# A change to a kernel

A Trainium2 kernel in raw Bass. Each change is traced through the code before it is run; then its result is given, and at the end why.

## The inputs

From the reference program:

~~~python
kernel_name = 'mk_xattn_seq_d2_seqx_r4_68b0c5'
~~~

The reference program's inputs, by name, type and shape:

~~~text
x: float32 [32, 128, 1024]
ctx_4096: float32 [32, 128, 1024]
L0_xattn_wq_rgb: float32 [128, 128]
L0_xattn_wk_rgb: float32 [128, 128]
L0_xattn_wv_rgb: float32 [128, 128]
L0_xattn_wq_point: float32 [128, 128]
L0_xattn_wk_point: float32 [128, 128]
L0_xattn_wv_point: float32 [128, 128]
L0_xattn_proj_r2p: float32 [128, 128]
L0_xattn_proj_p2r: float32 [128, 128]
L1_xattn_Wq: float32 [128, 128]
L1_xattn_bq: float32 [128]
L1_xattn_Wk: float32 [128, 128]
L1_xattn_bk: float32 [128]
L1_xattn_Wv: float32 [128, 128]
L1_xattn_bv: float32 [128]
L1_xattn_Wo: float32 [128, 128]
L1_xattn_bo: float32 [128]
L1_xattn_gn_w: float32 [128]
L1_xattn_gn_b: float32 [128]
~~~

## The kernel

This version passes the check below. Parts that the changes do not touch are left out, as marked.

~~~python
import concourse.bass as bass
from concourse import mybir
from concourse.alu_op_type import AluOpType as ALU
from contextlib import ExitStack
B, C, N, H = 32, 128, 1024, 8
EPS = 1e-5
PAIRS = B // 2
CH = N // C
HC = CH // 2
HALF = N // 2
QUADS = 4
H64 = C // 2
W32 = 32
TB = 4
PIECES = 4
# ... lines 16 to 19 left out
def cross_attention_pair_kernel(nc, x, y, weights, vectors, quad_rows, consts, out):
# ... lines 21 to 24 left out
    with ctx:
        def sb(name, shape, dt=f32):
            return ctx.enter_context(nc.sbuf_tensor(name, shape, dt))
        def pb(name, shape):
            return ctx.enter_context(nc.psum_tensor(name, shape, f32))
        def sem(name):
            return ctx.enter_context(nc.semaphore(name))
# ... lines 32 to 37 left out
        ident = cst[:, 0:C]
# ... lines 39 to 41 left out
        zero_eps = cst[:, k0:k0 + 4]
# ... lines 43 to 50 left out
        raw = [sb(f"raw{n}", [C, 2, N]) for n in range(4)]
        y_blocks = [sb(f"y_blocks{n}", [C, QUADS, N // QUADS]) for n in range(4)]
# ... lines 53 to 58 left out
        sk = sb("sk", [C, 2, C])
        smax = sb("smax", [C, 6])
        ssum = sb("ssum", [C, 6])
        sinv = sb("sinv", [C, 6])
# ... lines 63 to 69 stand in the diff
        cshift = [sb(f"cshift{n}", [C, 2]) for n in range(2)]
        pq_hi = [sb(f"pq_hi{n}", [C, 2, 2, C], f32r) for n in range(2)]
# ... lines 72 to 81 stand in the diff
        nscale = sb("nscale", [C, 2])
        nbias = sb("nbias", [C, 2])
        res = [sb(f"res{n}", [C, N]) for n in range(4)]
        tpx = [pb(f"tpx{n}", [C, HC, C]) for n in range(2)]
        gacc = pb("gacc", [C, HALF])
        mid = pb("mid", [C, 2, HALF])
        mid0, mid1 = mid[:, 0, :], mid[:, 1, :]
        stat = pb("stat", [C, HALF])
# ... lines 90 to 98 stand in the diff
        y_in = [sem(f"y_in{n}") for n in range(4)]
        blocks_in = [sem(f"blocks_in{n}") for n in range(4)]
        x_half_in = [sem(f"x_half_in{n}") for n in range(2)]
        y_half_in = [sem(f"y_half_in{n}") for n in range(2)]
        stored = [sem(f"stored{n}") for n in range(4)]
        prepared = sem("prepared")
        attn_zero = sem("attn_zero")
# ... lines 106 to 112 stand in the diff
        gram_ready = sem("gram_ready")
        u12_done = sem("u12_done")
        u3_done = sem("u3_done")
        u12_ready = sem("u12_ready")
# ... lines 117 to 139 left out
        split_hi = sem("split_hi")
        split_lo = sem("split_lo")
        o_done = sem("o_done")
        o_out = sem("o_out")
# ... lines 144 to 153 stand in the diff
        norm_ready = sem("norm_ready")
        normed = sem("normed")
        last_normed = sem("last_normed")
        def steps(eng, step):
# ... lines 158 to 164 left out
        BOTH = slice(0, 2)
        block = ctx.enter_context(nc.Block())
        @block.sync
        def _(sp):
            def load_x(h, n):
                sp.dma_start(raw[n][:, 0, :], x[4 * h + n]).then_inc(x_in[n], 16)
            def load_y(h, n):
                sp.dma_start(raw[n][:, 1, :], y[4 * h + n]).then_inc(y_in[n], 16)
            def load_blocks(h, n):
                blocks = y[4 * h + n].rearrange("(i c) (a m) -> i a c m", c=W32, a=QUADS)
                for i in range(QUADS):
                    sp.dma_start(y_blocks[n][:, i, :], blocks[i]).then_inc(blocks_in[n], 16)
            sp.dma_start(cst[:, :], consts).then_inc(consts_in, 16)
            for i in range(2):
                cols = slice(HALF * i, HALF * (i + 1))
                sp.dma_start(raw[0][:, 0, cols], x[0][:, cols]).then_inc(x_half_in[i], 16)
                sp.dma_start(raw[0][:, 1, cols], y[0][:, cols]).then_inc(y_half_in[i], 16)
            load_x(0, 1)
            load_y(0, 1)
            sp.dma_start(vec[:, :], vectors).then_inc(weights_in, 16)
            sp.dma_start(quad[:, :, :], quad_rows).then_inc(weights_in, 16)
            sp.dma_start(wt[:, :, :], weights).then_inc(weights_in, 16)
# ... lines 187 to 198 stand in the diff
                sp.wait_ge(split_lo, 2 * n + 2)
# ... lines 200 to 215 stand in the diff
                    if b == 1:
                        sp.wait_ge(last_normed, 2)
# ... lines 218 to 229 stand in the diff
                step(i, 0, True, True, True)
                step(i, 1, True, True, True)
            last = PAIRS // 2 - 1
            step(last, 0, True, True, True, refill=False)
            step(last, 1, True, True, True, refill=False)
            step(last + 1, 0, False, True, True)
            step(last + 1, 1, False, False, True)
            for n in range(4):
                sp.wait_ge(stored[n], 16 * (B // 4 + 1))
        @block.tensor
        def _(pe):
# ... lines 241 to 246 stand in the diff
            pe.wait_ge(ones_set, TB)
            def x_transpose(h, u, b, i):
                slot = 2 * u + b
                n = 2 * (4 * h + slot) + i
                if i == 0:
                    pe.wait_ge(x_in[slot], 16 * (h + 1))
                pe.wait_ge(xt_ready, n - 1)
                chunks = raw[slot][:, 0, :].rearrange("c (r m) -> c m r", m=CH)
# ... lines 255 to 281 stand in the diff
                if begin == 0 and end == CH:
                    pe.wait_ge(xt_ready, 2 * n + 2)
                    pe.wait_ge(yt_ready, 2 * n + 2)
                elif begin % HC == 0:
                    pe.wait_ge(xt_ready, 2 * n + begin // HC + 1)
                    pe.wait_ge(yt_ready, 2 * n + begin // HC + 1)
                if begin == 0 and not (isinstance(n, int) and n < 1):
                    pe.wait_ge(gram_ready, n)
                for c in range(begin, end):
                    mm = pe.matmul(gacc[:, 0:2 * C + 1], t[slot][:, c, C:2 * C], t[slot][:, c, :],
                                   start=(c == 0), stop=(c == CH - 1))
                if end == CH:
                    mm.then_inc(gram_done, 1)
            def out_half(h, u, b, half, last=False):
                bank = o_last[b][half] if last else oacc[half]
                slot = 2 * u + b
# ... lines 298 to 305 left out
                cols = slice(half * HALF, (half + 1) * HALF)
# ... lines 307 to 312 left out
                for s in range(2):
                    mm = pe.matmul(bank[:, :], pq_lo[u][:, b, s, :], xy_hi[slot][:, s, cols],
                                   start=False, stop=(s == 1))
                mm.then_inc(o_done, 1)
            def group_moments(p, bs=BOTH):
                pe.wait_ge(mom_ready, p + 1 + bs.start)
                pe.matmul(stat_mb[:, :, bs], mean_w, mom[:, :, bs], start=True, stop=True).then_inc(stat_done, 1)
            def u_products(p):
# ... lines 321 to 327 left out
                for a in range(2):
                    dst = mid0[:, a * 2 * C:(a + 1) * 2 * C]
                    mm = pe.matmul(dst, gram[:, a, 0:C], wt[:, 0:2, :], start=True, stop=True)
                mm.then_inc(u12_done, 1)
                for a in range(2):
                    mm = pe.matmul(mid1[:, a * C:(a + 1) * C], gram[:, a, C:2 * C], w("kT"), start=True, stop=True)
                mm.then_inc(u3_done, 1)
            def scores(p):
# ... lines 336 to 351 left out
                for j in range(4):
                    q = slice(W32 * j, W32 * (j + 1))
                    s3 = mid0[q, 4 * W32:6 * W32]
                    mm = pe.matmul(s3, w("bq_rows")[:, q], sk[:, :, q], start=False, stop=True)
                mm.then_inc(scores_done, 1)
            def z_operands(p):
                pe.wait_ge(attn_ready, p + 1)
            def z_products(p):
                for s in range(3):
                    for r in range(2):
                        i, a, name = ((0, s, "vp"), (1, s, "vr"))[r] if s < 2 else (2, r, "oT")
                        for g in range(2):
                            k = g ^ r
                            rows, cols = slice(H64 * g, H64 * (g + 1)), slice(H64 * k, H64 * (k + 1))
                            mm = pe.matmul(mid[cols, g, s * C:(s + 1) * C], attn[rows, 2 * i + a, :], w(name)[rows, :],
                                           start=True, stop=True, tile_position=(H64 * g, H64 * k))
                mm.then_inc(z_done, 1)
            def m_products(p, last):
# ... lines 370 to 372 left out
                pe.matmul(mid1[:, 0:2 * C], w("ppT"), z[:, 0, 0:2, :], start=True, stop=True)
                pe.matmul(mid1[:, 2 * C:4 * C], w_rot[:, 0, :], z[:, 1, 0:2, :], start=True, stop=True).then_inc(m12_done, 1)
                pe.matmul(mid0[:, 0:C], w("v"), z[:, 0, 2, :], start=True, stop=True)
                pe.matmul(mid0[:, C:2 * C], w_rot[:, 1, :], z[:, 1, 2, :], start=True, stop=True).then_inc(m3_done, 1)
                pe.wait_ge(abv_ready, p + 1)
                pe.matmul(mid0[:, 2 * C:2 * C + 2], w("oT"), abv[:, :], start=True, stop=True)\
                    .then_inc(wo_abv_done, 1)
            def pq_products(p):
                pe.wait_ge(n_ready, p + 1)
                for a in range(2):
                    for s in range(2):
                        k = 2 * a + s
                        mm = pe.matmul(mid1[:, k * C:(k + 1) * C], nmat[:, 1 - s, a, :], nmat[:, 2, a, :],
                                       start=True, stop=True)
                mm.then_inc(pq_done, 1)
# ... lines 388 to 445 stand in the diff
                    out_half(h - 1, u, 1, 1, True)
                    group_moments(p - 2, slice(1, 2))
            steps(pe, step)
        @block.scalar
        def _(act):
            def xt_out(h, u, b, i):
                slot = 2 * u + b
                n = 4 * h + slot
                act.wait_ge(x_transposed, 2 * n + i + 1)
                if i == 0 and not (isinstance(n, int) and n < TB):
                    act.wait_ge(gram_done, n - TB + 1)
                act.activation(t[slot][:, HC * i:HC * (i + 1), 0:C], tpx[i][:, :, :], ACT.Copy)\
                    .then_inc(xt_ready, 1)
            def keys_times_sums(p):
                if isinstance(p, int) and p < 1:
# ... lines 461 to 464 left out
                for a in range(2):
                    last = act.activation(sk[:, a, :], w("kT"), ACT.Copy, scale=gram[:, a, 2 * C:2 * C + 1])
                last.then_inc(sk_ready, 1)
            def norm_scale(p):
# ... lines 469 to 476 left out
            def u12_out(p):
                act.wait_ge(u12_done, p + 1)
                act.activation(u12[:, :, :, :], mid0[:, :], ACT.Copy).then_inc(u12_ready, 1)
            def exponent(p):
                act.wait_ge(shifted, p + 1)
                act.activation(probs[:, :, :], sc[:, :, :], ACT.Exp).then_inc(exp_ready, 1)
            def z_out_last(p):
                act.wait_ge(z_done, p + 1)
                bank = mid[:, 0, 0:3 * C].rearrange("p (s c) -> p s c", c=C)
                act.activation(z[0:H64, 0, :, :], bank[0:H64, :, :], ACT.Copy)
                act.activation(z[H64:C, 1, :, :], bank[H64:C, :, :], ACT.Copy).then_inc(z_ready, 1)
            def z_out(p):
                act.wait_ge(z_done, p + 1)
                act.activation(z[0:H64, :, :, :], mid[0:H64, :, 0:3 * C].rearrange("p r (s c) -> p r s c", c=C), ACT.Copy)
                act.activation(z[H64:C, :, :, :], mid[H64:C, ::-1, 0:3 * C].rearrange("p r (s c) -> p r s c", c=C),
                               ACT.Copy).then_inc(z_ready, 1)
            def pq_high(p, parity):
                act.wait_ge(pq_done, p + 1)
                act.activation(pq_hi[parity][:, :, :, :], mid1[:, :], ACT.Copy).then_inc(pqhi_ready, 1)
            def gram_out(p, b):
                n = 2 * p + b
                act.wait_ge(gram_done, n + 1)
                if b == 0 and not (isinstance(p, int) and p < 1):
                    act.wait_ge(u3_done, p)
                    act.wait_ge(u3_ready, p)
                    act.wait_ge(sk_ready, p)
                act.activation(gram[:, b, :], gacc[:, 0:2 * C + 1], ACT.Copy).then_inc(gram_ready, 1)
            def split_high(h, u, b, s, back):
                slot = 2 * u + b
# ... lines 506 to 513 left out
            def out_to_sbuf(h, u, b, half):
                n = 4 * h + 2 * u + b
                act.wait_ge(o_done, 2 * n + half + 1)
                if half == 0:
                    act.wait_ge(stored[2 * u + b], 16 * (h + 1))
                act.activation(res[2 * u + b][:, half * HALF:(half + 1) * HALF], oacc[half][:, :], ACT.Copy)\
                    .then_inc(o_out, 1)
            def normalise_last(h, u, b, halves):
                act.wait_ge(norm_ready, 2 * h + u + 2 + b)
                act.wait_ge(stored[2 * u + b], 16 * (h + 1))
                for half in halves:
                    last = act.activation(res[2 * u + b][:, half * HALF:(half + 1) * HALF], o_last[b][half][:, :],
                                          ACT.Identity, bias=nbias[:, b:b + 1], scale=nscale[:, b:b + 1])
                last.then_inc(normed, 1)
            def normalise(h, u, b):
# ... lines 529 to 534 stand in the diff
                    xt_out(h, u, 0, 0)
                    xt_out(h, u, 0, 1)
                    split_high(h, u, 0, 0, back)
                    xt_out(h, u, 1, 0)
                    split_high(h, u, 0, 1, back)
# ... lines 540 to 602 stand in the diff
        @block.vector
        def _(dve):
            dve.memset(warm[:, :], 0.0).then_inc(warm_set, 1)
            dve.memset(attn[:, :, :], 0.0).then_inc(attn_zero, 1)
# ... lines 607 to 609 left out
            dve.memset(gate[:, 2:3], 0.0).then_inc(normed, 2)
            dve.memset(gate[:, 8:9], 0.0).then_inc(x_in[0], 16)
            dve.memset(gate[:, 9:10], 0.0).then_inc(y_in[0], 16)
            dve.memset(gate[:, 7:8], 0.0).then_inc(norm_ready, 1)
            for n in range(4):
                dve.memset(gate[:, 3 + n:4 + n], 0.0).then_inc(stored[n], 16)
            dve.wait_ge(attn_zero, 1)
            def prepare():
# ... lines 618 to 620 left out
                dve.tensor_scalar(w("qpT"), w("qpT"), s0, None, ALU.mult).then_inc(prepared, 1)
                dve.tensor_scalar(w("qrT"), w("qrT"), s0, None, ALU.mult).then_inc(prepared, 1)
                dve.tensor_scalar(w("qT"), w("qT"), s1, None, ALU.mult).then_inc(prepared, 1)
                dve.tensor_scalar(w("bq_rows"), w("bq_rows"), s1, None, ALU.mult).then_inc(prepared, 1)
                dve.tensor_scalar(nbq[:, :], col("bq"), s1 * N, None, ALU.mult).then_inc(prepared, 1)
                dve.tensor_copy(mask6[:, 0:4, :], other_head.unsqueeze(1).broadcast_to([C, 4, W32]))
                dve.wait_ge(prepared, 5)
                for a in range(2):
                    last = dve.scalar_tensor_tensor(out=mask6[:, 4 + a, :], in0=bk32, scalar=nbq[:, :],
# ... lines 630 to 644 stand in the diff
                dst = t[slot][:, HC * i:HC * (i + 1), C:2 * C].rearrange("p m (i c) -> p m i c", c=W32)
                dve.transpose(dst, blocks[:, HC * i:HC * (i + 1)]).then_inc(yt_ready, 1)
            def pq_low(p, parity):
                dve.wait_ge(pqhi_ready, p + 1)
                dve.tensor_tensor(pq_lo[parity][:, :, :, :].rearrange("p a s c -> p (a s c)"), mid1[:, :],
                                  pq_hi[parity][:, :, :, :].rearrange("p a s c -> p (a s c)").bitcast(f32),
                                  ALU.subtract).then_inc(pqlo_ready, 1)
            def half_stats(h, u, b, half):
                n = 4 * h + 2 * u + b
                dve.wait_ge(o_out, 2 * n + half + 3)
                dve.bn_stats(hstat[:, b, half, :], res[2 * u + b][:, half * HALF:(half + 1) * HALF])\
                    .then_inc(hstat_ready, 1)
# ... lines 657 to 659 left out
            def half_moments(p, bs=BOTH):
                dve.wait_ge(hstat_ready, 4 * p + 2 * bs.stop)
                dve.memset(gate[:, 0:1], 0.0)
                for b in range(bs.start, bs.stop):
                    dve.bn_aggr(pstat[:, b, :], hstat[:, b, :, :]).then_inc(pstat_ready, 1)
            def partition_moments(p, u, bs=BOTH):
# ... lines 666 to 694 stand in the diff
                    dve.wait_ge(normed, 2 * p + 1)
                    dve.wait_ge(last_normed, 1)
                dve.tensor_scalar(nscale[:, b:b + 1], rstd[:, b:b + 1], col("gn_w"), None, ALU.mult)\
                    .then_inc(nscale_ready, 1)
                dve.wait_ge(nscale_ready, p + 1 + b)
                dve.scalar_tensor_tensor(out=nbias[:, b:b + 1], in0=cmu[:, b:b + 1], scalar=nscale[:, b:b + 1],
                                         in1=col("gn_b"), op0=ALU.mult, op1=ALU.add).then_inc(norm_ready, 1)
            def z_out_last(p):
                dve.wait_ge(z_done, p + 1)
                bank = mid[:, 1, 0:3 * C].rearrange("p (s c) -> p s c", c=C)
                dve.tensor_copy(z[0:H64, 1, :, :], bank[0:H64, :, :])
                dve.tensor_copy(z[H64:C, 0, :, :], bank[H64:C, :, :]).then_inc(z_bank1_ready, 1)
            def normalise_last(h, u, b, half):
                dve.wait_ge(norm_ready, 2 * h + u + 2 + b)
                dve.wait_ge(stored[2 * u + b], 16 * (h + 1))
                dve.tensor_scalar(res[2 * u + b][:, half * HALF:(half + 1) * HALF], o_last[b][half][:, :],
                                  nscale[:, b:b + 1], nbias[:, b:b + 1], ALU.mult, ALU.add).then_inc(last_normed, 1)
            def normalise(h, u, b):
                dve.wait_ge(norm_ready, 2 * h + u + 2)
                dve.tensor_scalar(res[2 * u + b][:, :], res[2 * u + b][:, :], nscale[:, b:b + 1], nbias[:, b:b + 1],
                                  ALU.mult, ALU.add).then_inc(last_normed, 1)
            def u3_out(p):
                dve.wait_ge(u3_done, p + 1)
                for a in range(2):
                    last = dve.scalar_tensor_tensor(out=u3[:, a, :], in0=w("bk_rows"),
                                                    scalar=gram[:, a, 2 * C:2 * C + 1],
                                                    in1=mid1[:, a * C:(a + 1) * C], op0=ALU.mult, op1=ALU.add)
                last.then_inc(u3_ready, 1)
            def shift_scores(p):
                dve.wait_ge(scores_done, p + 1)
                dve.tensor_tensor(sc[:, :, :], sc[:, :, :], mask6[:, :, :], ALU.add).then_inc(masked, 1)
                dve.wait_ge(masked, p + 1)
                dve.tensor_reduce(smax[:, :], sc[:, :, :], AX.X, ALU.max).then_inc(max_ready, 1)
                dve.wait_ge(max_ready, p + 1)
                dve.tensor_tensor(sc[:, :, :], sc[:, :, :], smax[:, :].unsqueeze(2).broadcast_to([C, 6, W32]),
                                  ALU.subtract).then_inc(shifted, 1)
            def softmax_out(p):
# ... lines 732 to 742 left out
                for j in range(QUADS):
                    q = slice(W32 * j, W32 * (j + 1))
                    half = slice(W32 * (j % 2), W32 * (j % 2 + 1))
                    last = dve.tensor_tensor(attn[q, :, half], probs[q, :, :],
# ... lines 747 to 750 left out
            def n12_out(p):
                dve.wait_ge(m12_done, p + 1)
                dve.tensor_tensor(nmat[:, 0:2, :, :].rearrange("p i a c -> p (i a) c"),
                                  mid1[:, :].rearrange("p (i c) -> p i c", c=C),
                                  ident.unsqueeze(1).broadcast_to([C, 4, C]), ALU.add)
            def n3_out(p):
                dve.wait_ge(m3_done, p + 1)
                dve.wait_ge(wo_abv_done, p + 1)
                dve.tensor_tensor(nmat[:, 2, :, :], mid0[:, 0:2 * C].rearrange("p (i c) -> p i c", c=C),
                                  ident.unsqueeze(1).broadcast_to([C, 2, C]), ALU.add).then_inc(n_ready, 1)
            def c_out(p, parity):
                dve.wait_ge(wo_abv_done, p + 1)
                dve.tensor_scalar(cshift[parity][:, :], mid0[:, 2 * C:2 * C + 2], col("bo"), None, ALU.add)\
                    .then_inc(c_ready, 1)
            def step(h, u, front, middle, back):
                p = 2 * h + u
# ... lines 767 to 829 stand in the diff
        @block.gpsimd
        def _(pool):
            pool.wait_ge(consts_in, 16)
            def split_low(h, u, b, s):
                slot = 2 * u + b
                pool.wait_ge(split_hi, 2 * (4 * h + slot) + s + 1)
                for c in range(PIECES):
                    cols = slice(c * N // PIECES, (c + 1) * N // PIECES)
                    piece = pool.tensor_tensor(xy_lo[slot][:, s, cols], raw[slot][:, s, cols],
                                               xy_hi[slot][:, s, cols].bitcast(f32), ALU.subtract)
                piece.then_inc(split_lo, 1)
            def deviation(p, bs=BOTH):
                pool.wait_ge(var_ready, p + 1 + bs.start)
                pool.tensor_tensor(rstd[:, bs], var[:, bs], neg_half[:, bs], ALU.pow).then_inc(rstd_ready, 1)
# ... lines 844 to 889 left out
~~~

## The check

Each version is built for the chip and then run in the instruction-level simulator with its race detector on. The run must end, and the outputs must be finite and agree with the reference within bounds. A version can fail by a data race, a semaphore race, a deadlock, NaN or inf, wrong values, a read of memory that it has not written, or a refusal by the build. The simulator fills memory that was never written with NaN and refuses most reads of bytes that still belong to an earlier tile. The race detector takes semaphore waits and drains, with what follows from them, as order. Queue order serves between TensorE's matmuls and transposes, except in the row-tile case below; on another engine it does not order a compute instruction's write after an earlier compute instruction's read, whatever the distance. It also counts as data races, when nothing orders them, two engines on one PSUM bank and 32-partition quadrant, reads included; two matmuls from different row tiles of one tiling mode into one bank and quadrant; and two Pool instructions in which different Q7 cores both read or both write the same 16 partitions, the cores being counted from each operand's start partition. A wait on an engine's compute instruction covers its earlier compute instructions. Most reads of SBUF or PSUM bytes last written under another tensor's name are refused, padding included.

## Change 1, to the kernel above

~~~diff
--- before.py
+++ after.py
@@ -63,7 +63,10 @@
         attn = sb("attn", [C, 6, H64])
         warm = sb("warm", [C, 4 * C])
         abv_m = sb("abv_m", [C, 2, W32])
-        abv_s = sb("abv_s", [C, 2])
+        square = sb("square", [C, 2])
+        gmean = sb("gmean", [C, 2])
+        gsquare = sb("gsquare", [C, 2])
+        gvar = sb("gvar", [C, 2])
         abv = sb("abv", [C, 2])
         z = sb("z", [C, 2, 3, C])
         nmat = sb("nmat", [C, 3, 2, C])
@@ -72,10 +75,7 @@
         pq_lo = [sb(f"pq_lo{n}", [C, 2, 2, C], f32r) for n in range(2)]
         gate = sb("gate", [1, 10])
         hstat = sb("hstat", [C, 2, 2, 6])
-        pstat = sb("pstat", [C, 2, 2])
         mom = sb("mom", [C, 2, 2])
-        gmom = sb("gmom", [C, 2, 2])
-        neg_var = sb("neg_var", [C, 2])
         var = sb("var", [C, 2])
         rstd = sb("rstd", [C, 2])
         cmu = sb("cmu", [C, 2])
@@ -90,9 +90,11 @@
         sc = mid0[:, 0:6 * W32].rearrange("p (i c) -> p i c", c=W32)
         probs = mid0[:, 6 * W32:12 * W32].rearrange("p (i c) -> p i c", c=W32)
         stat_mb = stat[:, 0:4].rearrange("p (m b) -> p m b", b=2)
+        pstat = stat[:, 8:12].rearrange("p (b m) -> p b m", m=2)
+        mean_s, abv_s = stat[:, 16:18], stat[:, 32:34]
         oacc = [pb(f"oacc{n}", [C, HALF]) for n in range(2)]
         o_last = [oacc, [gacc, mid1]]
-        y_first = [oacc, [mid0, mid1]]
+        y_early = [oacc, [mid0, mid1], oacc, oacc]
         consts_in = sem("consts_in")
         weights_in = sem("weights_in")
         x_in = [sem(f"x_in{n}") for n in range(4)]
@@ -106,7 +108,7 @@
         warm_set = sem("warm_set")
         ones_set = sem("ones_set")
         x_transposed = sem("x_transposed")
-        y_first_done = sem("y_first_done")
+        y_early_done = sem("y_early_done")
         xt_ready = sem("xt_ready")
         yt_ready = sem("yt_ready")
         gram_done = sem("gram_done")
@@ -144,10 +146,12 @@
         hstat_ready = sem("hstat_ready")
         pstat_ready = sem("pstat_ready")
         mean_ready = sem("mean_ready")
+        square_ready = sem("square_ready")
         mom_ready = sem("mom_ready")
         stat_done = sem("stat_done")
-        gmom_ready = sem("gmom_ready")
-        neg_var_ready = sem("neg_var_ready")
+        gmean_ready = sem("gmean_ready")
+        gsquare_ready = sem("gsquare_ready")
+        gvar_ready = sem("gvar_ready")
         var_ready = sem("var_ready")
         rstd_ready = sem("rstd_ready")
         nscale_ready = sem("nscale_ready")
@@ -187,12 +191,11 @@
             k = WNAMES.index("prT")
             sp.dma_start(w_rot[0:H64, :, :], weights[H64:C, k:k + 2, :]).then_inc(weights_in, 16)
             sp.dma_start(w_rot[H64:C, :, :], weights[0:H64, k:k + 2, :]).then_inc(weights_in, 16)
-            load_x(0, 2)
-            load_blocks(0, 2)
-            load_x(0, 3)
-            load_blocks(0, 3)
-            load_y(0, 2)
-            load_y(0, 3)
+            for n in range(2, 4):
+                load_x(0, n)
+                load_y(0, n)
+            for n in range(2):
+                load_blocks(1, n)
             def refill_slot(h, u, b, first):
                 n = 4 * h + 2 * u + b
                 sp.wait_ge(split_hi, 2 * n + 2)
@@ -200,16 +203,17 @@
                 sp.wait_ge(x_transposed, 2 * n + 2)
                 load_x(h + 1, 2 * u + b)
                 if first:
-                    sp.wait_ge(y_first_done, 2 * b + 2)
+                    sp.wait_ge(y_early_done, 2 * n + 2)
+                    load_y(h + 1, 2 * u + b)
+                    if u == 1:
+                        load_blocks(h + 1, 2 * u + b)
                 else:
                     sp.wait_ge(yt_ready, 2 * n + 2)
-                load_blocks(h + 1, 2 * u + b)
-                load_y(h + 1, 2 * u + b)
-            def store(h, u, b, front, middle):
+                    load_blocks(h + 1, 2 * u + b)
+                    load_y(h + 1, 2 * u + b)
+            def store(h, u, b, middle):
                 q = 4 * h + 2 * u + b - 4
-                if front:
-                    sp.wait_ge(normed, q + 3)
-                elif middle:
+                if middle:
                     sp.wait_ge((normed, last_normed)[b], (q + 3, 1)[b])
                 else:
                     sp.wait_ge(normed, q + 2)
@@ -218,12 +222,11 @@
                 sp.dma_start(out[q], res[2 * u + b][:, :]).then_inc(stored[2 * u + b], 16)
             def step(h, u, front, middle, back, refill=True):
                 if front and refill:
-                    refill_slot(h, u, 0, not middle)
-                if back:
-                    store(h, u, 0, front, middle)
-                    store(h, u, 1, front, middle)
-                if front and refill:
-                    refill_slot(h, u, 1, not middle)
+                    for b in range(2):
+                        refill_slot(h, u, b, isinstance(h, int) and h == 0)
+                if back and not front:
+                    store(h, u, 0, middle)
+                    store(h, u, 1, middle)
             step(0, 0, True, False, False)
             step(0, 1, True, True, False)
             with sp.Fori(1, PAIRS // 2 - 1) as i:
@@ -241,6 +244,9 @@
             def warm_up():
                 for k in range(WARM):
                     pe.matmul(oacc[0][:, 0:3 * C], warm[:, 0:C], warm[:, C:4 * C], start=True, stop=True)
+            def keep_warm(count):
+                for k in range(count):
+                    pe.matmul(tpx[0][:, 0, :], warm[:, 0:C], warm[:, C:2 * C], start=True, stop=True)
             pe.wait_ge(warm_set, 1)
             warm_up()
             pe.wait_ge(consts_in, 16)
@@ -255,27 +261,29 @@
                 for c in range(HC):
                     mm = pe.transpose(tpx[i][:, c, :], chunks[:, HC * i + c], ident)
                 mm.then_inc(x_transposed, 1)
-            def x_transpose_first(b, i):
-                if b == 0:
+            def x_transpose_early(n, i):
+                if n == 0:
                     pe.wait_ge(x_half_in[i], 16)
-                else:
-                    if i == 0:
-                        pe.wait_ge(x_in[1], 16)
-                    pe.wait_ge(xt_ready, i + 1)
+                elif i == 0:
+                    pe.wait_ge(x_in[n], 16)
+                if n > 0:
+                    pe.wait_ge(xt_ready, 2 * n - 1 + i)
                 for c in range(HC):
                     cols = slice((HC * i + c) * C, (HC * i + c + 1) * C)
-                    mm = pe.transpose(tpx[i][:, c, :], raw[b][:, 0, cols], ident)
+                    mm = pe.transpose(tpx[i][:, c, :], raw[n][:, 0, cols], ident)
                 mm.then_inc(x_transposed, 1)
-            def y_transpose_first(b, i):
-                if b == 0:
+            def y_transpose_early(n, i):
+                if n == 0:
                     pe.wait_ge(y_half_in[i], 16)
                 elif i == 0:
-                    pe.wait_ge(y_in[1], 16)
-                bank = y_first[b][i][:, :].rearrange("p (c r) -> p c r", r=C)
+                    pe.wait_ge(y_in[n], 16)
+                if n > 1:
+                    pe.wait_ge(yt_ready, (1, 5)[n - 2] + i)
+                bank = y_early[n][i][:, :].rearrange("p (c r) -> p c r", r=C)
                 for c in range(HC):
                     cols = slice((HC * i + c) * C, (HC * i + c + 1) * C)
-                    mm = pe.transpose(bank[:, c, :], raw[b][:, 1, cols], ident)
-                mm.then_inc(y_first_done, 1)
+                    mm = pe.transpose(bank[:, c, :], raw[n][:, 1, cols], ident)
+                mm.then_inc(y_early_done, 1)
             def gram_chunks(h, u, b, begin, end):
                 slot = 2 * u + b
                 n = 4 * h + slot
@@ -388,58 +396,75 @@
             def step(h, u, front, middle, back):
                 p = 2 * h + u
                 if front and not middle:
-                    x_transpose_first(0, 0)
-                    y_transpose_first(0, 0)
-                    x_transpose_first(0, 1)
-                    y_transpose_first(0, 1)
+                    x_transpose_early(0, 0)
+                    y_transpose_early(0, 0)
+                    x_transpose_early(0, 1)
+                    y_transpose_early(0, 1)
                     gram_chunks(h, u, 0, 0, 4)
-                    x_transpose_first(1, 0)
-                    y_transpose_first(1, 0)
+                    x_transpose_early(1, 0)
+                    y_transpose_early(1, 0)
                     gram_chunks(h, u, 0, 4, 8)
-                    x_transpose_first(1, 1)
-                    y_transpose_first(1, 1)
+                    x_transpose_early(1, 1)
+                    y_transpose_early(1, 1)
                     gram_chunks(h, u, 1, 0, 8)
-                if front and middle:
+                elif front and not back:
+                    x_transpose_early(2, 0)
+                    x_transpose_early(2, 1)
+                    y_transpose_early(2, 0)
+                    y_transpose_early(2, 1)
+                    u_products(p - 1)
+                    gram_chunks(h, u, 0, 0, 4)
+                    scores(p - 1)
+                    gram_chunks(h, u, 0, 4, 8)
+                    x_transpose_early(3, 0)
+                    x_transpose_early(3, 1)
+                    y_transpose_early(3, 0)
+                    y_transpose_early(3, 1)
+                    z_operands(p - 1)
+                    z_products(p - 1)
+                    gram_chunks(h, u, 1, 0, 4)
+                    m_products(p - 1, False)
+                    gram_chunks(h, u, 1, 4, 6)
+                    pq_products(p - 1)
+                    gram_chunks(h, u, 1, 6, 8)
+                elif front:
                     x_transpose(h, u, 0, 0)
                     x_transpose(h, u, 0, 1)
-                if middle:
                     u_products(p - 1)
-                if back and (front or middle):
                     out_half(h - 1, u, 0, 0)
-                if back and front:
                     out_half(h - 1, u, 0, 1)
-                if middle:
                     scores(p - 1)
-                if back and middle and not front:
+                    out_half(h - 1, u, 1, 0)
+                    out_half(h - 1, u, 1, 1)
+                    x_transpose(h, u, 1, 0)
+                    gram_chunks(h, u, 0, 0, 3)
+                    z_operands(p - 1)
+                    gram_chunks(h, u, 0, 3, 4)
+                    z_products(p - 1)
+                    gram_chunks(h, u, 0, 4, 8)
+                    x_transpose(h, u, 1, 1)
+                    group_moments(p - 2)
+                    m_products(p - 1, False)
+                    gram_chunks(h, u, 1, 0, 4)
+                    pq_products(p - 1)
+                    gram_chunks(h, u, 1, 4, 8)
+                elif middle:
+                    u_products(p - 1)
+                    out_half(h - 1, u, 0, 0)
+                    scores(p - 1)
                     out_half(h - 1, u, 0, 1)
                     out_half(h - 1, u, 1, 0)
                     out_half(h - 1, u, 1, 1)
                     z_operands(p - 1)
-                if back and front:
-                    out_half(h - 1, u, 1, 0)
-                    out_half(h - 1, u, 1, 1)
-                if front and middle:
-                    x_transpose(h, u, 1, 0)
-                    gram_chunks(h, u, 0, 0, 3)
-                    z_operands(p - 1)
-                    gram_chunks(h, u, 0, 3, 4)
-                if middle:
                     z_products(p - 1)
-                if front and middle:
-                    gram_chunks(h, u, 0, 4, 8)
-                    x_transpose(h, u, 1, 1)
-                if middle:
-                    m_products(p - 1, not front)
-                if back and (front or middle):
-                    group_moments(p - 2)
-                if front and middle:
-                    gram_chunks(h, u, 1, 0, 4)
-                if middle:
+                    keep_warm(4)
+                    m_products(p - 1, True)
+                    keep_warm(2)
                     pq_products(p - 1)
-                if front and middle:
-                    gram_chunks(h, u, 1, 4, 8)
-                if back and not front and not middle:
+                    keep_warm(2)
+                else:
                     out_half(h - 1, u, 0, 0, True)
+                    group_moments(p - 3)
                     out_half(h - 1, u, 0, 1, True)
                     out_half(h - 1, u, 1, 0, True)
                     group_moments(p - 2, slice(0, 1))
@@ -529,6 +554,10 @@
                 act.wait_ge(norm_ready, 2 * h + u + 2)
                 act.activation(res[2 * u + b][:, :], res[2 * u + b][:, :], ACT.Identity,
                                bias=nbias[:, b:b + 1], scale=nscale[:, b:b + 1]).then_inc(normed, 1)
+            def store(h, u, b):
+                q = 4 * h + 2 * u + b - 4
+                act.wait_ge(normed, q + 3)
+                act.dma_start(out[q], res[2 * u + b][:, :]).then_inc(stored[2 * u + b], 16)
             def step(h, u, front, middle, back):
                 p = 2 * h + u
                 if front and not middle:
@@ -540,63 +569,62 @@
                     gram_out(p, 0)
                     xt_out(h, u, 1, 1)
                     split_high(h, u, 1, 0, back)
+                    split_high(h, u, 1, 1, back)
                     gram_out(p, 1)
                     keys_times_sums(p)
-                if middle:
+                elif front and not back:
+                    xt_out(h, u, 0, 0)
+                    xt_out(h, u, 0, 1)
                     u12_out(p - 1)
-                if front and middle:
+                    split_high(h, u, 0, 0, back)
+                    exponent(p - 1)
+                    gram_out(p, 0)
+                    xt_out(h, u, 1, 0)
+                    xt_out(h, u, 1, 1)
+                    z_out(p - 1)
+                    split_high(h, u, 0, 1, back)
+                    split_high(h, u, 1, 0, back)
+                    pq_high(p - 1, 1 - u)
+                    gram_out(p, 1)
+                    keys_times_sums(p)
+                    split_high(h, u, 1, 1, back)
+                elif front:
+                    u12_out(p - 1)
                     xt_out(h, u, 0, 0)
-                if back and (front or middle):
                     out_to_sbuf(h - 1, u, 0, 0)
-                if front and middle:
                     xt_out(h, u, 0, 1)
-                if front and middle and not back:
-                    split_high(h, 0, 1, 1, False)
-                if back and front:
                     out_to_sbuf(h - 1, u, 0, 1)
                     split_high(h, u, 0, 0, back)
-                if middle:
                     exponent(p - 1)
-                if back and middle and not front:
-                    out_to_sbuf(h - 1, u, 0, 1)
-                if back and middle:
                     out_to_sbuf(h - 1, u, 1, 0)
-                if back and front:
                     split_high(h, u, 0, 1, back)
-                if back and middle:
                     out_to_sbuf(h - 1, u, 1, 1)
-                if front and middle:
                     xt_out(h, u, 1, 0)
-                if back and front:
                     split_high(h, u, 1, 0, back)
-                if front and middle:
                     z_out(p - 1)
-                if middle and not front:
-                    z_out_last(p - 1)
-                if front and middle:
                     gram_out(p, 0)
                     xt_out(h, u, 1, 1)
-                if front and middle and not back:
-                    split_high(h, u, 0, 0, back)
-                if back and front:
                     split_high(h, u, 1, 1, back)
-                if middle:
-                    pq_high(p - 1, 1 - u)
-                if back and (front or middle):
                     norm_scale(p - 2)
                     normalise(h - 1, u, 0)
-                if front and middle and not back:
-                    split_high(h, u, 0, 1, back)
-                if front and middle:
+                    pq_high(p - 1, 1 - u)
+                    store(h, u, 0)
                     gram_out(p, 1)
-                if back and front:
                     normalise(h - 1, u, 1)
-                if front and middle:
                     keys_times_sums(p)
-                if front and middle and not back:
-                    split_high(h, u, 1, 0, back)
-                    split_high(h, u, 1, 1, back)
-                if back and not front and not middle:
+                    store(h, u, 1)
+                elif middle:
+                    u12_out(p - 1)
+                    out_to_sbuf(h - 1, u, 0, 0)
+                    exponent(p - 1)
+                    out_to_sbuf(h - 1, u, 0, 1)
+                    out_to_sbuf(h - 1, u, 1, 0)
+                    out_to_sbuf(h - 1, u, 1, 1)
+                    z_out_last(p - 1)
+                    pq_high(p - 1, 1 - u)
+                    norm_scale(p - 2)
+                    normalise(h - 1, u, 0)
+                else:
                     normalise_last(h - 1, u, 0, range(2))
                     normalise_last(h - 1, u, 1, range(1))
             steps(act, step)
@@ -630,15 +658,15 @@
                                                     in1=other_head, op0=ALU.mult, op1=ALU.add)
                 last.then_inc(prepared, 1)
                 dve.wait_ge(prepared, 6)
-            def y_first_out(b, i):
-                dve.wait_ge(y_first_done, 2 * b + i + 1)
-                dve.tensor_copy(t[b][:, HC * i:HC * (i + 1), C:2 * C],
-                                y_first[b][i][:, :].rearrange("p (c r) -> p c r", r=C)).then_inc(yt_ready, 1)
+            def y_early_out(n, i):
+                dve.wait_ge(y_early_done, 2 * n + i + 1)
+                dve.tensor_copy(t[n][:, HC * i:HC * (i + 1), C:2 * C],
+                                y_early[n][i][:, :].rearrange("p (c r) -> p c r", r=C)).then_inc(yt_ready, 1)
             def y_transpose(h, u, b, i):
                 slot = 2 * u + b
                 n = 4 * h + slot
                 if i == 0:
-                    dve.wait_ge(blocks_in[slot], 16 * QUADS * (h if u == 0 else h + 1))
+                    dve.wait_ge(blocks_in[slot], 16 * QUADS * h)
                     if not (isinstance(n, int) and n < TB):
                         dve.wait_ge(gram_done, n - TB + 1)
                 blocks = y_blocks[slot][:, :, :].rearrange("p i (c m) -> p m i c", c=W32)
@@ -666,29 +694,25 @@
                 count = p + 1 + bs.start
                 dve.wait_ge(pstat_ready, 2 * p + bs.stop)
                 dve.wait_ge(c_ready, p + 1)
+                dve.tensor_tensor(mean_s[:, bs], pstat[:, bs, 0], cshift[u][:, bs], ALU.add)
                 dve.tensor_tensor(mom[:, 0, bs], pstat[:, bs, 0], cshift[u][:, bs], ALU.add).then_inc(mean_ready, 1)
                 dve.wait_ge(mean_ready, count)
-                for b in range(bs.start, bs.stop):
-                    mean = mom[:, 0, b:b + 1]
-                    last = dve.scalar_tensor_tensor(out=mom[:, 1, b:b + 1], in0=mean, scalar=mean, in1=pstat[:, b, 1:2],
-                                                    op0=ALU.mult, op1=ALU.add)
-                last.then_inc(mom_ready, 1)
-            def moments_out(p, bs=BOTH):
-                dve.wait_ge(stat_done, p + 1 + bs.start)
-                dve.tensor_tensor(gmom[:, :, bs], stat_mb[:, :, bs], zero_eps.rearrange("p (m b) -> p m b", b=2)[:, :, bs],
-                                  ALU.add).then_inc(gmom_ready, 1)
-            def neg_variance(p, u, bs=BOTH):
-                dve.wait_ge(gmom_ready, p + 1 + bs.start)
-                for b in range(bs.start, bs.stop):
-                    mean = gmom[:, 0, b:b + 1]
-                    last = dve.scalar_tensor_tensor(out=neg_var[:, b:b + 1], in0=mean, scalar=mean,
-                                                    in1=gmom[:, 1, b:b + 1], op0=ALU.mult, op1=ALU.subtract)
-                last.then_inc(neg_var_ready, 1)
-                dve.wait_ge(norm_ready, p + 1 + bs.start)
-                dve.tensor_tensor(cmu[:, bs], cshift[u][:, bs], gmom[:, 0, bs], ALU.subtract)
-            def variance(p, bs=BOTH):
-                dve.wait_ge(neg_var_ready, p + 1 + bs.start)
-                dve.tensor_scalar(var[:, bs], neg_var[:, bs], -1.0, EPS, ALU.mult, ALU.max).then_inc(var_ready, 1)
+                dve.tensor_tensor(square[:, bs], mean_s[:, bs], mom[:, 0, bs], ALU.mult).then_inc(square_ready, 1)
+                dve.wait_ge(square_ready, count)
+                dve.tensor_tensor(mom[:, 1, bs], pstat[:, bs, 1], square[:, bs], ALU.add).then_inc(mom_ready, 1)
+            def variance(p, u, bs=BOTH):
+                count = p + 1 + bs.start
+                dve.wait_ge(stat_done, count)
+                dve.tensor_copy(gmean[:, bs], stat_mb[:, 0, bs]).then_inc(gmean_ready, 1)
+                dve.wait_ge(norm_ready, count)
+                dve.tensor_tensor(cmu[:, bs], cshift[u][:, bs], stat_mb[:, 0, bs], ALU.subtract)
+                dve.wait_ge(gmean_ready, count)
+                dve.tensor_tensor(gsquare[:, bs], stat_mb[:, 0, bs], gmean[:, bs], ALU.mult).then_inc(gsquare_ready, 1)
+                dve.wait_ge(gsquare_ready, count)
+                dve.scalar_tensor_tensor(out=gvar[:, bs], in0=stat_mb[:, 1, bs], scalar=EPS, in1=gsquare[:, bs],
+                                         op0=ALU.add, op1=ALU.subtract).then_inc(gvar_ready, 1)
+                dve.wait_ge(gvar_ready, count)
+                dve.tensor_scalar(var[:, bs], gvar[:, bs], EPS, None, ALU.max).then_inc(var_ready, 1)
             def norm_scale_last(p, b):
                 dve.wait_ge(rstd_ready, p + 1 + b)
                 if b == 0:
@@ -767,63 +791,68 @@
                 if front and not middle:
                     for b in range(2):
                         for i in range(2):
-                            y_first_out(b, i)
+                            y_early_out(b, i)
                     prepare()
-                if front and middle:
+                elif front and not back:
+                    y_early_out(2, 0)
+                    y_early_out(2, 1)
+                    u3_out(p - 1)
+                    shift_scores(p - 1)
+                    softmax_out(p - 1)
+                    y_early_out(3, 0)
+                    y_early_out(3, 1)
+                    n12_out(p - 1)
+                    n3_out(p - 1)
+                    c_out(p - 1, 1 - u)
+                    pq_low(p - 1, 1 - u)
+                elif front:
                     y_transpose(h, u, 0, 0)
-                if middle:
                     u3_out(p - 1)
-                if front and middle:
                     y_transpose(h, u, 0, 1)
-                if back and (front or middle):
                     half_stats(h - 1, u, 0, 0)
-                if middle:
                     shift_scores(p - 1)
-                if back and front:
                     half_stats(h - 1, u, 0, 1)
-                if middle:
                     softmax_out(p - 1)
-                if front and middle:
                     y_transpose(h, u, 1, 0)
-                if back and middle and not front:
-                    half_stats(h - 1, u, 0, 1)
-                if back and (front or middle):
                     half_stats(h - 1, u, 1, 0)
                     half_stats(h - 1, u, 1, 1)
                     half_moments(p - 2)
                     partition_moments(p - 2, u)
-                if front and middle:
                     y_transpose(h, u, 1, 1)
-                if middle and not front:
-                    z_out_last(p - 1)
-                if middle:
+                    variance(p - 2, u)
                     n12_out(p - 1)
                     n3_out(p - 1)
                     c_out(p - 1, 1 - u)
-                if back and (front or middle):
-                    moments_out(p - 2)
-                    neg_variance(p - 2, u)
-                    variance(p - 2)
-                if middle:
                     pq_low(p - 1, 1 - u)
-                if middle and not front:
-                    normalise(h - 1, u, 1)
-                if back and not front and not middle:
+                elif middle:
+                    u3_out(p - 1)
+                    half_stats(h - 1, u, 0, 0)
+                    shift_scores(p - 1)
+                    softmax_out(p - 1)
+                    half_stats(h - 1, u, 0, 1)
+                    z_out_last(p - 1)
+                    half_stats(h - 1, u, 1, 0)
+                    n12_out(p - 1)
+                    n3_out(p - 1)
+                    c_out(p - 1, 1 - u)
+                    half_stats(h - 1, u, 1, 1)
+                    pq_low(p - 1, 1 - u)
+                    half_moments(p - 2)
+                    partition_moments(p - 2, u)
+                    variance(p - 2, u)
+                else:
                     half_stats_last(h - 1, u, 0, 0)
                     half_stats_last(h - 1, u, 0, 1)
                     half_moments(p - 2, slice(0, 1))
                     partition_moments(p - 2, u, slice(0, 1))
+                    normalise(h - 1, 0, 1)
                     half_stats_last(h - 1, u, 1, 0)
-                    moments_out(p - 2, slice(0, 1))
-                    neg_variance(p - 2, u, slice(0, 1))
-                    variance(p - 2, slice(0, 1))
+                    variance(p - 2, u, slice(0, 1))
                     norm_scale_last(p - 2, 0)
                     half_stats_last(h - 1, u, 1, 1)
                     half_moments(p - 2, slice(1, 2))
                     partition_moments(p - 2, u, slice(1, 2))
-                    moments_out(p - 2, slice(1, 2))
-                    neg_variance(p - 2, u, slice(1, 2))
-                    variance(p - 2, slice(1, 2))
+                    variance(p - 2, u, slice(1, 2))
                     norm_scale_last(p - 2, 1)
                     normalise_last(h - 1, u, 1, 1)
             steps(dve, step)
~~~

### Trace

1. Hunks in order.
- Buffers: `square`, `gmean`, `gsquare`, `gvar` are new in SBUF. `pstat`, `mean_s` and `abv_s` become columns 8:12, 16:18 and 32:34 of PSUM bank `stat`. `gmom` and `neg_var` go.
- `y_early` maps images 0 to 3 to oacc, mid0/mid1, oacc, oacc, with semaphores `y_early_done`, `square_ready`, `gmean_ready`, `gsquare_ready`, `gvar_ready`.
- SP: new load order, `refill_slot`, and stores only where not `front`.
- PE: `keep_warm` on tpx[0], early transposes for images 0 to 3, `step` rewritten, one `group_moments` moved.
- ACT: `store` DMAs, reordered `step`.
- DVE: `y_early_out`, block count `16 * QUADS * h`, `partition_moments` and `variance` rewritten, reordered `step`.

2. Operand legality. The Trainium skill's PSUM page says a VectorE instruction may take at most one tensor input from PSUM, the second reading as zeros. `mean_s` and `mom[:, 0]` use pstat (PSUM) and cshift. `square` uses mean_s (PSUM) and mom. `mom[:, 1]` uses pstat and square. `cmu` uses cshift and stat_mb. `gsquare` uses stat_mb and gmean. `gvar` uses stat_mb and gsquare. Each has one PSUM tensor, and the PSUM writes are fp32. The users of `abv_s` are in left-out lines, so nothing can be concluded against it. The bank count stays tpx 2 + gacc 1 + mid 2 + stat 1 + oacc 2 = 8.

3. Can PE write `stat` while DVE uses that bank? `group_moments(p)` waits `mom_ready`, which is the last instruction of `partition_moments`. After it DVE runs `y_transpose(h, u, 1, 1)` in a steady step, which leaves stat alone, and then `variance` waits `stat_done`. In the drain, `normalise` and `half_stats_last(1, 0)` sit between and touch res and gacc. DVE's reads in `variance(p)` precede the next `mom_ready`, which covers earlier instructions. The bank never has two engines at once on the printed lines.

4. DVE hazards within the chain. RAW: mean_s precedes the instruction carrying `mean_ready`, so that wait covers it; square, gmean, gsquare and gvar each have a wait. WAR: pstat is rewritten at p+1 after its last read by `mom[:, 1]`; DVE waited `stat_done`, and PE waited `mom_ready`, so that read is done. mom's PE read is covered likewise. gvar and var are rewritten after `norm_ready`, which follows ACT, Pool's `deviation` and `var_ready`. cmu waits `norm_ready` count: 1 at p=0 from the gate memset, 16 at p=14+1, 17 for the second slice. These are ordered.

5. Early transposes. `x_transpose_early` waits xt_ready 2n-1+i: n=1 gives 1, 2; n=2 gives 3, 4; n=3 gives 5, 6, exactly the copy-out of the previous image's same half. For y, n=2 waits yt_ready 1, 2 (image 0 left oacc) and n=3 waits 5, 6 (image 2 left it). mid0/mid1 from image 1 are freed before `u_products(0)`, since `gram_chunks(h, u, 1, 0, 8)` waited yt_ready 4. `out_half` at h=1 reuses oacc after gram chunks of slot 3 waited 7 and 8. x and y both use contiguous 128-column chunks for these images, so their Gram sums match.

6. Loads. y_blocks[0] and [1] receive `load_blocks(1, n)` at the start and reach 64. Slots 2 and 3 get theirs in `refill_slot(0, 1, ...)`, also 64. `y_transpose` at h=1 waits 64*1. At i=1 the refill waits yt_ready 2n+2 (10 for n=4) before block set 2. With `Fori(1, 7)` loads reach h=7. raw's y half is overwritten after y_early_done 2, 4, 6, 8, split_hi and split_lo. The counts agree.

7. Does step (0,1) lock? PE: x2, y2, `u_products`, half the gram of image 2, `scores`, its other half, then x3, y3, then z. DVE: y2, u3, shift, softmax, y3, n12. ACT: xt2, u12, exponent, gram_out, xt3, z_out, splits, pq_high, gram_out. `scores` needs u12 and u3, both earlier on their queues; x3 needs xt_ready 5, 6, already signalled. Image 3's gram start needs gram_ready 3, issued after exponent. pq_high precedes gram_out(p, 1), and `pq_products` precedes gram chunks 6 to 8. There is no cycle.

8. Does the steady step lock, with ACT's pq_high now behind `norm_scale`? norm_scale needs rstd, var, stat_done; PE issues `group_moments(p - 2)` before `m_products`, and DVE issues `variance` before `n12_out`. Of PE's work, ACT's earlier items (xt_out, z_out, split_high, gram_out of slot 0) need only what is placed before group_moments. Pool's queue is left out, but its split_low inputs are all issued by ACT before norm_scale. The chain advances.

9. Stores on ACT. `store(1,0,0)`: q=0 waits normed 3 = 2 + the first normalise; b=1 waits 4. Waits on ACT's own completions order the DMA read after the write. stored reaches 16 + 7*16 from h=1..7, and SP's last store makes 144 = 16*(8+1). `out_to_sbuf` waits 16*(h+1), so res is not overwritten early. The SP increments come after ACT has waited the earlier ones.

10. Drain. In step (8,0), p=16: DVE's `variance(14)` waits stat_done 15, but PE issues group_moments(14) only in the next step, after `out_half(7, 1, 0, 0, True)`. Could that out_half need DVE past variance? Its pq_low is issued by DVE before half_moments, and oacc[0] is freed by ACT's out_to_sbuf ahead of norm_scale. So PE reaches it. `normalise(7, 0, 1)` then waits norm_ready 16 = 1+15 and raises last_normed to 1. `norm_scale_last` waits normed 31 = 2+28+1 and last_normed 1, both reached earlier. SP's b=1 waits 1 and later 2 fit.

11. `keep_warm` writes tpx[0] in step (8,0) only. The last ACT read of it, xt_out of slot 3 half 0, was waited for by PE's gram chunks (xt_ready 2n+1). Its operand `warm` is memset and waited on. The write is safe.

12. Forecast: no fault was met. The riskiest access is the DVE scratch sharing bank `stat` with PE's moment matmul; `mom_ready` before the matmul and `dve.wait_ge(stat_done, count)` after it close it. The residual risk is the unseen use of `abv_s`.

Verdict before the run: it passes the check (chance of passing: 85 in 100).

### Result

The version passed the check. It also gave the right result on a Trainium2 chip.

## Why change 1 passed

A near version failed with a data race:

~~~text
RaceCondition: Single-core race (core 0)
READ(cmu) without proper synchronization with prior op WRITE(cmu) which is DVE instruction #83, but this READ is only synchronized with DVE instructions through #82.
Prior Instruction I-1543 : DVE TensorTensor out=[dt.float32@cmu_set:[[2, 128], [1, 2]]] in=[dt.float32@cshift0_set:[[2, 128], [1, 2]], dt.float32@stat_set:[[512, 128], [1, 2]]] op=AluOpType.subtract 
[cut]
~~~

From that version to this one:

~~~diff
--- before.py
+++ after.py
@@ -705,4 +705,6 @@
                 dve.wait_ge(stat_done, count)
                 dve.tensor_copy(gmean[:, bs], stat_mb[:, 0, bs]).then_inc(gmean_ready, 1)
+                dve.wait_ge(norm_ready, count)
+                dve.tensor_tensor(cmu[:, bs], cshift[u][:, bs], stat_mb[:, 0, bs], ALU.subtract)
                 dve.wait_ge(gmean_ready, count)
                 dve.tensor_tensor(gsquare[:, bs], stat_mb[:, 0, bs], gmean[:, bs], ALU.mult).then_inc(gsquare_ready, 1)
@@ -711,7 +713,5 @@
                                          op0=ALU.add, op1=ALU.subtract).then_inc(gvar_ready, 1)
                 dve.wait_ge(gvar_ready, count)
-                dve.wait_ge(norm_ready, count)
                 dve.tensor_scalar(var[:, bs], gvar[:, bs], EPS, None, ALU.max).then_inc(var_ready, 1)
-                dve.tensor_tensor(cmu[:, bs], cshift[u][:, bs], stat_mb[:, 0, bs], ALU.subtract)
             def norm_scale_last(p, b):
                 dve.wait_ge(rstd_ready, p + 1 + b)
~~~

The place most easily broken is `cmu`, which DVE writes in `variance` for the normalisation that follows. The only chain to another engine that starts inside `variance` itself, on the printed lines, is `var_ready`, then Pool's `deviation`, then `rstd_ready`. That chain covers `cmu` only if `cmu` is written no later than the instruction that raises `var_ready`. The passing code writes `cmu` right after the `gmean` copy, with `gsquare` and `gvar` between it and the `var` instruction that carries `.then_inc(var_ready, 1)`. The check's rule decides: "A wait on an engine's compute instruction covers its earlier compute instructions".

The near version wrote `cmu` after that `var` instruction, with no increment on it. The message fits: the write is DVE #83, and the read is synchronized only through #82, which is then likely the `var` instruction. The reader is cut off. It is likely ACT's `norm_scale`, whose body is left out, because DVE's `norm_scale_last` waits on `nscale_ready`, raised by a DVE instruction after `cmu`.

The move keeps the other direction safe. `dve.wait_ge(norm_ready, count)` moved up with the write, so the previous biases, whose completion raises `norm_ready`, are done before `cmu` is overwritten. For p=0 the count of 1 comes from the `gate` memset.

The trace in hindsight. The forecast rested on steps 3 to 11, whose printed counts recompute: stores end at 144 = 16·9, and `normed` 31 = 2+28+1.

Step 4 checked `cmu` only against overwriting, through `norm_ready`. It did not ask which increment carries the new value to its reader, and that is the fault the near version met. Step 12 instead named bank `stat` as the riskiest access; its closing there is sound.

Step 2 left `abv_s` open, and step 8 leaned on Pool's left-out order. The simulator pass settles both for the check. The separate chip run gave the right result.

To carry over. When a write is moved within a chain that signals another engine through one semaphore, check that it stands at or before the instruction carrying the increment the reader's wait leads back to, and that the wait guarding the old value moves with it.
